# A change to a kernel

A Trainium2 kernel in raw Bass. Each change is traced through the code before it is run; then its result is given, and at the end why.

## The inputs

From the reference program:

~~~python
kernel_name = 'mk_decoder_preln_d2_seqx_r4_0f6842'
~~~

The reference program's inputs, by name, type and shape:

~~~text
x: float32 [32, 256, 256]
ctx_1024: float32 [32, 256, 256]
_lenS2: int32 [32]
L0_attn_wq: float32 [256, 256]
L0_attn_wk_a: float32 [64, 256]
L0_attn_wk_b: float32 [256, 64]
L0_attn_wv_a: float32 [64, 256]
L0_attn_wv_b: float32 [256, 64]
L0_attn_wo: float32 [256, 256]
L0_xattn_Wq: float32 [1024, 256]
L0_xattn_bq: float32 [1024]
L0_xattn_Wk: float32 [1024, 256]
L0_xattn_bk: float32 [1024]
L0_xattn_Wv: float32 [1024, 256]
L0_xattn_bv: float32 [1024]
L0_xattn_Wo: float32 [256, 1024]
L0_xattn_bo: float32 [256]
L0_ffn_w_router: float32 [256]
L0_ffn_W1: float32 [256, 1024]
L0_ffn_b1: float32 [1024]
L0_ffn_W2: float32 [1024, 256]
L0_ffn_b2: float32 [256]
L1_attn_Wq: float32 [256, 256]
L1_attn_bq: float32 [256]
L1_attn_Wk: float32 [256, 256]
L1_attn_bk: float32 [256]
L1_attn_Wv: float32 [256, 256]
L1_attn_bv: float32 [256]
L1_attn_Wo: float32 [256, 256]
L1_attn_bo: float32 [256]
L1_xattn_Wq: float32 [256, 256]
L1_xattn_Wk: float32 [256, 256]
L1_xattn_Wv: float32 [256, 256]
L1_xattn_Wo: float32 [256, 256]
L1_ffn_weight: float32 [256, 256]
L1_ffn_alpha: float32 [1]
L1_ffn_bias: float32 [256]
~~~

## The kernel

This version passes the check below. Parts that the changes do not touch are left out, as marked.

~~~python
import numpy as np
import concourse.bass as bass
from concourse import mybir
from contextlib import ExitStack
F32 = mybir.dt.float32
BF16 = mybir.dt.bfloat16
I32 = mybir.dt.int32
ALU = mybir.AluOpType
ACT = mybir.ActivationFunctionType
AX = mybir.AxisListType
P = 128
B, S, D = 32, 256, 256
H, HD = 16, 16
XD = 64
FF = 1024
NT = S // P
ND = D // P
HT = P // HD
PAIRS = H // 2
KEEP = int(S * (1.0 - 0.9))
CAP = S // 2
NJ, NU = 16, 16
QUADS = NJ // 2
EPS = 1e-5
BIG = 2.0 ** 64
FAR = 2.0 ** 100
NEG = -(2.0 ** 68)
ROUNDS = (KEEP + 7) // 8
assert KEEP % 8 == 1 and ROUNDS == 4
WEIGHTS = {
    "wq0": [P, ND, D], "wq0s": [P, ND, D], "wlat": [P, ND, P], "wkb": [P, D], "wkbs": [P, D],
    "ropec": [P, D], "ropes": [P, D], "ident": [P, P], "wvb": [P, D], "wo0": [P, ND, D], "hmask": [P, 2], "sel": [P, QUADS, P],
    "xwq": [P, ND, H * XD], "xwk": [P, ND, H * XD], "xwv": [P, ND, H * XD], "xwo": [P, 8, D],
    "xb": [XD, 3, H], "xbo": [P, D], "wrt": [P, ND, P], "w1": [P, ND, FF], "b1": [P, FF // P],
    "w2": [P, FF // P, D], "b2": [1, D],
    "swq": [P, ND, D], "swk": [P, ND, D], "swv": [P, ND, D], "swo": [P, ND, D],
    "sbq": [P, ND], "sbk": [P, ND], "sbv": [P, D], "sbo": [P, D],
    "cwq": [P, ND, D], "cwk": [P, ND, D], "cwv": [P, ND, D], "cwo": [P, ND, D],
    "wt": [P, ND, D], "alpha": [P, 1], "fbias": [P, D],
    "lower": [P, NT, S], "iota": [P, S], "groupq": [8, NJ * H * NU], "groupk": [8, NJ * H * NU],
    "keyid": [P, NT],
}
FIRST = list(WEIGHTS)[:12]
def runs(text):
    return "".join(t[0] * int(t[1:] or 1) for t in text.split())
ORDER_START = {
    "pe": runs("m21 s m99"), "act": runs("m99"), "dve": runs("m20 s m99"), "pool": runs("m99"),
}
ORDER_FIRST = {
    "pe": runs("""
        h4 m h4 m h2 m h m h m h2 m h2 m2 h2 m2 h m3 h m h m h3 m2 h3 m2 h2 m h m h3 m2 h2 m h3 m3 h t m h m h m h m h m2 h13 m h5 t h t h t
        h t m h2 t m h2 m h m h m t h2 m t h t h t h m2 h t2 h t2 h m t h m t h t2 h m h2 m t h4 t2 m t h2 m h m t h3 t m2 t h t m h m t m h
        m2 t h m t h t m h m2 t h t m t m2 t m t h m t h m t h t h2 t h9 t h"""),
    "act": runs("""
        m h12 m h3 m h m h2 m h m h17 t h2 m h5 m2 h5 m h m h5 m h m h5 m2 h6 m2 h6 m2 h m h m h m2 h m h m h m h12 t h2 t5 h t2 h4 m t2 m
        t2 h4 m2 h m t h m h3 t4 h2 t h3 t h t3 h3 t h t h2 t2 h t3 h2 t2 h3 t4 h3 t h t h4 t h t h t h5 t h t4 h2 t h3 m t h t2 m h5 t2 h
        t2 m2 t h5 t m2 h m t3 h m t m t3 h m t m h m t m2 h t h t3 m t m t3 m2 t3 m t4 h m t h3 t h4 t"""),
    "dve": runs("""
        h t h2 m h m13 h m5 h m h14 m3 h4 m h11 t m h t h t h m3 t12 m t m t2 m t2 m t3 h m2 t m t4 h2 m t3 h t h m t m t h m2 h t3 h t h m
        t m3 t h t3 h t h t4 h3 t2 h t18 h3 m2 h m h7 t3 h2 t m h t"""),
    "pool": runs("""
        h m h3 m3 h8 m h t h2 t h2 t h t h m2 t15 h t3 h t h t5 h t m t2 h t3 h2 t3 h t15 h4 t"""),
}
ORDER_LAST = {
    "pe": runs("""
        h2 t h c2 t h t h t h t h c h t h c h3 c t c2 h t c h t h t h m h t h c2 h t c2 t2 c h c2 t h2 c2 t c t c t c2 t c2 h2 t c t c2 t c
        h2 c2 t c m h c h2 m2 t c h t h2 t m c m h c h2 t m2 h t m t h m t m h m c m h t h2 m h2 m t m2 t m2 t m2 h m h m t m t h t h2 m t
        m2 h3 t h t h4 m h2 m2 h c h t m t m h t m t c2 t h3 c h2 t c h3 t2 h2 t h2 c t h t h t c h t c3 t h c t h t2 h2 c t c h4 c2 t h t c
        t c h c t c2 h t2 h2 t h c2 t h3 t c2 t c h t h c h t h c2 h c t h t h c t c t h t h t c2 h c t h2 t h8 c h c t c t c t c t c h t c2
        t3 c t2 c t2 c t2 c t c t c t2 c2 t c5 t c t2 c3 t c2 t c t2 c t c2 t4 c3 t3 c t5 c15 t c18"""),
    "act": runs("""
        h c h3 c t c h t4 m t2 h2 t2 h2 t2 h4 c t2 h3 c h t h t h t3 h t h t h2 t h t2 h4 t3 h2 t h t h3 t3 c h4 c t2 c2 t2 c t c t h4 t c3
        t3 h c t c t c t2 c2 t h t h3 c2 h t c t h c t c h4 t h t c m t2 m h m h2 t h3 t h t m2 h2 c t h3 t h t4 h3 t h2 t h t h c t2 h2 t3
        h m h t m2 t m t m t2 m2 t m t m h t m h m h t2 m h m2 h t h m t h m4 h t h c h t5 m c h t h2 t2 c h t c h t h3 t h t h2 t h t h t2
        h t h2 t h2 t3 h4 t2 h t3 h2 t h2 t3 h4 t2 h2 t h t h t2 h4 t3 h c t h5 t2 c h c t h5 t c t c t2 c2 h t c2 h t4 h2 t h2 c t h c t h3
        t2 h2 t2 h c2 t2 c h3 t h2 t c h c t2 h t h t c2 t h t c t h t h t3 c t4 h t h c h2 t h c h c h t c3 t9 h t22 c t4 c2 t2 c2 t3 c t2
        c3 t2 c t c2 t c2 t c t2 c t4 c2 t2 c t3 c t12 c t6 c t4 c2 t c17 t c7"""),
    "dve": runs("""
        t h2 c3 t m t c2 t h2 m t9 m c2 t c2 t5 c t2 c2 t c t c3 h c5 t3 h t2 h t4 h t3 h t6 h t4 h t h t h m c3 t3 h t3 c3 h2 c t2 m h t m
        c h c t m5 h m h t m4 t m4 t7 h3 t2 h t h8 t4 c h2 c t c t h t2 m3 t c m h2 t2 h t11 c t c2 t7 c2 t c t c2 h t c2 t c3 t h c h c2 t2
        h2 t3 h t3 h3 t6 h t h t5 h t2 h t2 h t2 h t h t7 c t c t c t2 h4 c4 h3 t h2 t h2 t c t2 h c3 h c2 h t3 c4 t c2 t2 c t2 c t8 h t c2
        t5 c t c2 t4 c2 t c t24 c3 t3 c t c t c t2 c t4 c t4 c t5 c5 t c24"""),
    "pool": runs("""
        c2 t c h t2 h2 t h m t12 c m t3 m h t11 h t4 h t3 h c3 h t4 h t h2 t m t5 h t h t c t2 h t2 c2 h t h t h t12 h t6 h c t3 h t3 h t3 h
        t6 h t3 h t3 h t h t8 h3 c5 t c t20 c t12 h t9 c2 t c t8 c t2 c7"""),
}
ORDER = {
    "pe": runs("""
        h3 c t c t h c t c t c h c2 t c h t h2 c h c h t h c h c h t h t c t c h2 c h c t c h c2 h t c t c t h c2 m h t h c2 h c h c2 h2 t c
        h t c t c h3 c t m h2 t h t2 c h2 m c m2 t h m2 t h2 m t m2 t h2 m h m t h m h m t m t m t m4 t m3 c h t m h t m3 t m2 h m h t m h t
        m t m h4 t h4 t h c t h3 c t h t c t c2 t m c h2 c2 h t h2 c2 h t h2 c h t h c t h c t h c2 h t c h t c h c2 t c h t c2 h2 c2 t h2
        c3 t h2 c t h c t h2 c t h c h2 t h m t c t c h2 m2 t m h m2 h2 t m t m h2 m t m h2 m2 t h t m t m t m2 t m3 h m3 t m t h m3 t m h
        m2 h t m h t m t m h4 t h4 t h c h t h2 c t h c t c t c h c2 t c h t h c h2 c h t h c h c h t h t c t c h2 c h c t c h c h c t c t c
        t h c2 h t h c2 h c2 h c m h2 t c h t c t c h2 c t m h3 t h t2 c h2 m c m2 t h m2 t h m h t m h t m h m h m h t m h m t m t m t m5 t
        c m2 h t m h t m3 t m h m2 h t m h t m t m h4 t h4 t h c h3 c t2 h t c t c2 m t c2 h2 c h2 t h c2 h t h2 c h t h c t h c t h c h c t
        c h t c h c2 t c h c t c h2 c2 t h c3 t h3 c t h c t h c h t h c h2 t h m t c t c h2 m2 t m h m2 h2 m t m h t h m t m h2 m2 t h t m
        t m t m2 t m4 h m2 t m t h m3 t m h m2 h t m h t m t m h5 c h t h2 t h t h"""),
    "act": runs("""
        h2 c h t c h c h t h c t2 h t2 c h t5 h t h2 t h3 m t h2 t2 h t h2 t h t h2 t c2 h2 c t2 h2 t c2 h t h t2 c h2 t c2 t h2 t h2 c t c2
        h t h3 t c3 h4 t c h t h2 c t h3 c t c h t c h2 t h3 t h t c t h4 t h t3 h m t h2 t h3 t c h t h t h3 m4 t4 h2 t2 h t h t h t h2 t4
        m t m t m2 t m2 t m t c m2 t4 m2 t h m3 h t3 m2 t m2 h t h t m t h t m h t h2 c h c t h t h t c t3 h t3 c h t h t h7 t3 h2 t2 h3 t2
        h t h2 c t h2 t c2 h t h c2 t h2 t c t c t m t h2 t c h4 t c3 h4 t2 c3 h2 t h2 c t3 h t c h5 c2 h t c h t h4 t3 h c h5 t4 h t h m h
        t h c h3 t m t2 h m h m t m t h3 t2 h t2 h3 t3 h2 t5 m t m t m t2 m4 t2 m2 t2 m2 t h m3 t h t2 m2 t m h m t h m t2 h t m h t h c h2
        t h c h2 c t h t c t4 h c h t4 h t h2 t h3 t h t h3 t m t h t h t h2 t c2 h t h t h2 c t c2 t h t c h t h2 t c2 t h2 t h2 c t c t c
        h4 t c3 h4 t2 c h c h2 t h3 c t c h t c h t h4 t c h t2 h4 t h t3 h m t h2 t h3 t c t h2 t h2 m4 t3 h t h2 t h t h t h t h t h t4 m
        t m2 t c m2 t m2 t2 m2 t4 m2 h t m3 h t3 m2 t m2 t h2 t m t h t m h t h2 t h c h2 t h c t c t2 h t2 c h t3 h t h6 t3 h t h4 t3 h t h
        c t h3 c2 t h t h c2 t h2 t3 c m c t h2 t c h4 t c3 h4 t c t c2 h2 t h2 c t4 c h6 c2 h t c h t h4 t h t2 c h5 t4 h t h m t c h4 t h
        t2 m h2 m2 t m t h t h3 t h t2 h2 t h t h t6 m t m t2 m t m4 t2 m2 t2 m2 t h m3 h t3 m h m t m t m h m t2 h t m h t h2 t c"""),
    "dve": runs("""
        c2 t h c h t c t2 c h2 t c4 m c2 t4 c t c t2 c2 t c3 t c3 t2 m t8 m t2 h t3 h2 t h t h t h t4 h2 t c3 m h t h t h t c t c h c t c t2
        h2 t4 c t2 m2 h m2 h m2 t m4 t m3 t m2 t m t4 h t2 h2 t2 h t5 h t2 c h6 m h2 m2 t2 m t2 h3 c t c t2 c h c t2 h c3 m c t c2 t2 c3 t c
        t4 c6 t13 m h t2 h2 m t h2 t4 h2 t3 h m h t c3 t h t2 c h c h c t c h t4 c h t3 h t m3 t m2 h m3 t m4 t m2 t m t2 m t3 h t h2 t2 h
        t7 h t h6 m2 h m t m h t3 h c2 t h c t2 h2 c t c h t c3 m c3 t c t3 c t2 c t c t c3 t c3 t7 m t3 h m t5 h2 t h t2 h2 t3 h t h t c3 h
        m t h t h c t c t h c t c h t2 h t4 c t h2 m2 t m4 t m4 t m5 t m t6 h t h2 t3 h t5 h t h6 c m3 t h m t3 c h2 c2 h t2 h t c h t h t
        c3 m c t c2 t2 c2 t c t c t3 c6 t12 h m t2 h2 t m t h t2 h t2 h2 t3 h m h t c3 t h2 t2 c2 h c t c t2 h t2 h t c t2 h t m4 t m4 h t
        m4 t m t2 m3 t3 h t2 h t h t h t7 h t h6 m3 h t3 m h t h2 t c"""),
    "pool": runs("""
        c2 t h t2 c h2 t h t6 c t2 m t9 h2 t m t2 m h t h t3 h c t c t2 c t2 h t2 h t h t4 m t3 h c h t3 m t6 h2 t c2 t3 h2 t3 h t3 c t6 h
        t5 m t h t h m t3 h t2 h c2 t h c t7 h2 t4 m t3 h2 t2 c t h t6 c t2 h t m t h c h t3 h t3 c t9 h t3 h m h t3 m t2 h t c t c t h t2 h
        c t4 h2 t2 m t2 c t3 h2 m t9 h c2 t2 h t h t h t6 c t2 h t7 h t2 m t h t3 m h t h t2 c3 t2 h t4 h2 t h t5 m t3 h2 t3 h t5 c h t2"""),
}
LAPS = 4
FILL = {"t": ["00020100", "02010111", "00020101", "02010011"],
        "h": ["20111000100", "00211000000", "00121000100", "01111100000"],
        "c": ["00", "12", "21", "12"],
        "m": ["110", "010", "110", "010"]}
FILL_FIRST = {"t": ["02221000"],
        "h": ["21122000220", "22221000002"],
        "m": ["020", "100"]}
FILL_LAST = {"t": ["22200100", "22201000", "22222222"],
        "h": ["12000121000", "22222011000"],
        "c": ["10", "00", "12", "12"],
        "m": ["000"]}
COUNTS = dict(crs_ex=16, crs_k=1, crs_kT=1, crs_m3=1, crs_m3p=1, crs_nm=16, crs_on=2, crs_onT=1, crs_ont=1, crs_ot=2, crs_ott=1, crs_pv=8, crs_q=1,
              crs_qT=2, crs_rd=2, crs_s=16, crs_sp=4, crs_st=16, crs_v=1, crs_va=1, crs_x=1, crs_y=1, ctxA_in=16, ctxB_in=16, dveC=1,
              dveH=2, dveT=240, hm_ev=48, hm_ex=32, hm_nm=8, hm_o=8, hm_ot=8, hm_pn=8, hm_proj=12, hm_pt=8, hm_rr=8, hm_s=8, hm_tr=8,
              hm_vev=4, hm_vtr=4, hm_x2=1, hm_xb=1, hm_y=1, latT=1, lat_ps=1, len_in=16, lin_o=1, lin_xb=1, lin_y=1, ln0_rstd=1, ln0_stat=5,
              ln0_tr=1, ln0_xT=1, ln0_xn=2, ln1_rstd=1, ln1_stat=5, ln1_tr=1, ln1_xT=1, ln1_xn=2, ln2_rstd=1, ln2_stat=5, ln2_tr=1,
              ln2_xT=1, ln2_xn=2, ln3_rstd=1, ln3_stat=5, ln3_tr=1, ln3_xT=1, ln3_xn=2, ln4_rstd=1, ln4_stat=5, ln4_tr=1, ln4_xT=1,
              ln4_xn=2, ln5_rstd=1, ln5_stat=5, ln5_tr=1, ln5_xT=1, ln5_xn=2, mask_row=2, md_e=8, md_gate=1, md_h=2, md_hid=8, md_pickT=1,
              md_ptr=1, md_sel=1, md_selT=1, md_sps=1, md_srow=1, md_u=1, md_x3=2, md_xh=1, md_y=1, md_yff=1, mla_ex=16, mla_k=1, mla_kT=1,
              mla_m3=1, mla_m3p=1, mla_nm=16, mla_on=2, mla_onT=1, mla_ont=1, mla_ot=2, mla_ott=1, mla_pv=8, mla_q=1, mla_qT=2, mla_rd=2,
              mla_s=16, mla_sp=4, mla_st=16, mla_v=1, mla_va=1, mla_x=1, mla_y=1, sp_mul=16, sp_nm=16, sp_sc=16, sp_tk=16, sp_top=16,
              sp_xb=1, spa_ex=32, spa_k=1, spa_kT=2, spa_nm=16, spa_on=2, spa_onT=1, spa_ont=1, spa_ot=8, spa_ott=1, spa_pt=16, spa_pv=8,
              spa_q=1, spa_qT=4, spa_rd=2, spa_s=16, spa_tr=16, spa_v=1, spa_va=1, spa_x=1, spa_y=1, stored=16, x_in=16)
def program(nc, x_in, ctx_in, lens_in, w_in, out):
    es = ExitStack()
    with es:
        def sb(name, shape, dt=F32):
            return es.enter_context(nc.sbuf_tensor(name, shape, dt))
        def sem(name):
            return es.enter_context(nc.semaphore(name))
        skip = ("groupq", "groupk", "wt", "wq0s", "wkbs", "ropec", "ropes", "sel")
        w = {n: sb(n, shape) for n, shape in WEIGHTS.items() if n not in skip}
        weff = sb("weff", [P, ND, D])
        ones = sb("ones", [P, P])
        mask_lhs = sb("mask_lhs", [P, P], BF16)
        ident_b = sb("ident_b", [P, P], BF16)
        sel_b = sb("sel_b", [P, QUADS, P], BF16)
        sbq2 = sb("sbq2", [P, 2, ND])
        half_neg = sb("half_neg", [P, NT])
        bq8 = sb("bq8", [XD, H])
        tern = sb("tern", [P, 4])
        def banks(name, n):
            return [es.enter_context(nc.psum_tensor(f"{name}{i}", [P, 512], F32)) for i in range(n)]
        bankT, bankM, bankH = banks("bankT", 2), banks("bankM", 4), banks("bankH", 2)
        def norm_buffers(p):
            return dict(st=sb(p + "_st", [P, NT, 6]), mv=sb(p + "_mv", [P, NT, 2]), rs=sb(p + "_rs", [P, NT]),
                        xn=sb(p + "_xn", [P, NT, D]), xT=sb(p + "_xT", [P, ND, S]))
        xin = sb("xin", [P, NT, D])
        xa = sb("xa", [P, NT, D])
        x3b = sb("x3b", [P, NT, D])
        x4 = sb("x4", [P, NT, D])
        ctxA = sb("ctxA", [P, ND, S])
        ctxB = sb("ctxB", [P, ND, S])
        lnH, lnT, lnM = norm_buffers("lnH"), norm_buffers("lnT"), norm_buffers("lnM")
        def attention_buffers(p, ln):
            return dict(kT=sb(p + "kT", [P, ND, S]), q2=sb(p + "q2", [P, ND, 2, S]), va=sb(p + "va", [P, NT, H, 2 * HD]),
                        ot=sb(p + "ot", [P, 4, S]), on=ln["xn"], onT=ln["xT"], rd=sb(p + "rd", [P, 2, NT, HT]))
        bufM = attention_buffers("m_", lnM)
        bufM.update(nm=sb("m_nm", [P, NT, QUADS, 2]), res=sb("m_res", [P, NT, QUADS, 2]),
                    sp=sb("m_sp", [P, NT, 2, 32], BF16), m3=sb("m_m3", [P, 2 * S], BF16),
                    pT=[sb(f"m_pT{k}", [P, 2, 2 * S]) for k in range(2)])
        lnF = dict(st=sb("lnF_st", [P, NT, 6]), mv=sb("lnF_mv", [P, NT, 2]), rs=sb("lnF_rs", [P, NT]),
                   xn=bufM["pT"][0][:, 0, :].rearrange("p (t d) -> p t d", t=NT), xT=bufM["pT"][0][:, 1, :].rearrange("p (d s) -> p d s", d=ND))
        latT = lnF["xn"][:, 0, :]
        bufT = attention_buffers("t_", lnT)
        bufT.update(nm=sb("t_nm", [P, H, NT]), pr=sb("t_pr", [P, 2, NT, S]), pt=sb("t_pt", [P, 2, NT, S]))
        sc = sb("sc", [P, 3, NT, S])
        wk = sb("wk", [P, 2, NT, S])
        m8 = sb("m8", [P, 2, ROUNDS - 1, NT, 8])
        m8_last = sb("m8_last", [P, 2, NT, 16])
        mx0 = sb("mx0", [P, H, NT])
        taken = sp_ = bufT["pr"]
        xq_area = sb("xq_area", [P, NJ * H * NU])
        xk_area = sb("xk_area", [P, NJ * H * NU])
        xqT = xq_area[0:XD + 8, :].rearrange("p (g h u) -> p g (h u)", g=2 * NJ, h=H)
# ... lines 198 to 238 left out
        class Signals(dict):
            def __missing__(self, name):
                self[name] = sem(name)
                return self[name]
        g = Signals()
        with nc.Block() as block:
            @block.sync
            def _(sp):
                for n in FIRST:
                    sp.dma_start(w[n][:], w_in[n]).then_inc(s_w, 16)
                sp.dma_start(xin[:], x_in[0]).then_inc(g["x_in"], 16)
            @block.vector
            def _(dve):
# ... lines 252 to 255 left out
                nc.vector.memset(half_neg[:], -0.5).then_inc(s_set, 1)
                nc.vector.memset(m8_last[:], -BIG).then_inc(s_set, 1)
                nc.vector.memset(bufM["va"][:], 1.0).then_inc(s_set, 1)
                nc.vector.memset(bufT["va"][:], 1.0).then_inc(s_set, 1)
                dve.wait_ge(s_w, 16 * len(FIRST))
                for wt, ws, wide in ((w["wq0"], w["wq0s"], True), (w["wkb"], w["wkbs"], False)):
                    cos, sin = w["ropec"][:], w["ropes"][:]
                    if wide:
                        cos, sin = (a.unsqueeze(1).broadcast_to([P, ND, D]) for a in (cos, sin))
                    nc.vector.tensor_tensor(wt[:], wt[:], cos, ALU.mult).then_inc(s_rope, 1)
                    nc.vector.tensor_tensor(ws[:], ws[:], sin, ALU.mult).then_inc(s_rope, 1)
                dve.wait_ge(s_rope, 4)
                nc.vector.tensor_tensor(w["wq0"][:], w["wq0"][:], w["wq0s"][:], ALU.add).then_inc(s_rope, 1)
                nc.vector.tensor_tensor(w["wkb"][:], w["wkb"][:], w["wkbs"][:], ALU.add).then_inc(s_rope, 1)
                nc.vector.tensor_copy(ident_b[:], w["ident"][:]).then_inc(s_set, 1)
                nc.vector.tensor_copy(sel_b[:], w["sel"][:]).then_inc(s_set, 1)
                dve.wait_ge(s_set, 2)
                for r in range(0, P, 32):
                    one = nc.vector.memset(mask_lhs[r:r + 1, :], 1.0)
                one.then_inc(s_set, 1)
                dve.wait_ge(s_rope, 6)
                dve.wait_ge(s_set, 11)
        n0 = 11
        def load_others(sp):
            for n in others:
                sp.dma_start(w[n][:], w_in[n]).then_inc(s_w2, 16)
            sp.dma_start(xq_area[XD:XD + 8, :], w_in["groupq"]).then_inc(s_group, 16)
            sp.dma_start(xk_area[XD:XD + 8, :], w_in["groupk"]).then_inc(s_group, 16)
            sp.wait_ge(s_w2, 16 * len(others))
            sp.wait_ge(s_group, 32)
        def setup_pe(pe):
            pe.wait_ge(s_set, n0 + 1)
            nc.tensor.matmul(bankH[0][:, 0:1], ones[:], tern[:, 0:1], start=True, stop=True).then_inc(s_sum, 1)
            yield
        def setup_dve(dve):
            dve.wait_ge(s_w2, 16 * len(others))
            nc.vector.tensor_reduce(tern[:, 0:1], w["wt"][:], AX.XY, ALU.add,
                                    apply_absolute_value=True).then_inc(s_set, 1)
            nc.vector.tensor_scalar(bq8[:], w["xb"][:, 0, :], XD ** -0.5, None, ALU.mult).then_inc(s_set, 1)
            for j in range(2):
                nc.vector.tensor_scalar(sbq2[:, j, :], w["sbq"][:], w["hmask"][:, j:j + 1], None, ALU.mult).then_inc(s_set, 1)
            dve.wait_ge(s_sum, 1)
            nc.vector.tensor_scalar(tern[:, 1:2], bankH[0][:, 0:1], 1.0 / (D * D), 0.7, ALU.mult, ALU.mult).then_inc(s_set, 1)
            nc.vector.tensor_scalar(tern[:, 2:3], bankH[0][:, 0:1], 1.0 / (D * D), -0.7, ALU.mult, ALU.mult).then_inc(s_set, 1)
            dve.wait_ge(s_set, n0 + 6)
            nc.vector.tensor_scalar(weff[:], w["wt"][:], tern[:, 1:2], w["alpha"][:, 0:1], ALU.is_gt, ALU.mult).then_inc(s_set, 1)
            nc.vector.tensor_scalar(tern2[:], w["wt"][:], tern[:, 2:3], w["alpha"][:, 0:1], ALU.is_lt, ALU.mult).then_inc(s_set, 1)
            dve.wait_ge(s_set, n0 + 8)
            nc.vector.tensor_tensor(weff[:], weff[:], tern2[:], ALU.subtract).then_inc(s_set, 1)
            dve.wait_ge(s_set, n0 + 9)
            yield
        lap = {"n": 0}
        first, last = {}, {}
        def name_of(s):
            return next(n for n, x in g.items() if x is s)
        def owner(name):
            for letter, begins in (("c", ("crs_", "ln4_", "ln5_", "lin_", "len_in", "mask_row", "ctxB_in", "stored", "dveC")),
                                   ("m", ("mla_", "lat", "ln0_", "x_in", "ctxA_in")), ("h", ("hm_", "md_", "ln1_", "ln2_", "dveH")),
                                   ("t", ("sp_", "spa_", "ln3_", "dveT"))):
                if name.startswith(begins):
                    return letter
        def here(letter):
            return letter in first and first[letter] <= lap["n"] <= last[letter]
        def at(s, v):
            name = name_of(s)
            return s, v + (lap["n"] - first[owner(name)]) * COUNTS[name]
        def past(eng, *names):
            for n in names:
                o = owner(n)
                before = min(lap["n"], last[o] + 1) - first[o] if o in first else 0
                if before > 0:
                    eng.wait_ge(g[n], before * COUNTS[n])
        def fill(letter, place, to):
            table = {"loop": FILL, "first": FILL_FIRST, "last": FILL_LAST}.get(lap["of"], {})
            if letter in table:
                for _ in range(int(table[letter][lap["n"] - first[letter]][place])):
                    nc.tensor.matmul(to, w["xwq"][:, 0, 0:P], w["xwq"][:, 1, 0:P], start=True, stop=True)
        def ln_dve(dve, k, x, ln):
            for t in range(NT):
                nc.vector.bn_stats(ln["st"][:, t, :], x[:, t, :]).then_inc(g[f"ln{k}_stat"], 1)
            yield
            dve.wait_ge(*at(g[f"ln{k}_stat"], 2))
            for t in range(NT):
                nc.vector.bn_aggr(ln["mv"][:, t, :], ln["st"][:, t, :]).then_inc(g[f"ln{k}_stat"], 1)
        def ln_pool(pool, k, ln):
            yield
            pool.wait_ge(*at(g[f"ln{k}_stat"], 4))
            nc.gpsimd.tensor_scalar(ln["rs"][:], ln["mv"][:, :, 1], EPS, 1.0, ALU.add, ALU.mult).then_inc(g[f"ln{k}_stat"], 1)
            yield
            pool.wait_ge(*at(g[f"ln{k}_stat"], 5))
            nc.gpsimd.tensor_tensor(ln["rs"][:], ln["rs"][:], half_neg[:], ALU.pow).then_inc(g[f"ln{k}_rstd"], 1)
        def ln_dve2(dve, k, x, ln):
            dve.wait_ge(*at(g[f"ln{k}_rstd"], 1))
            for t in range(NT):
                nc.vector.tensor_scalar(ln["xn"][:, t, :], x[:, t, :], ln["mv"][:, t, 0:1], ln["rs"][:, t:t + 1],
                                        ALU.subtract, ALU.mult).then_inc(g[f"ln{k}_xn"], 1)
        def ln_pe(pe, k, ln, bank, free=None):
            yield
            pe.wait_ge(*at(g[f"ln{k}_xn"], 2))
            if free is not None:
                pe.wait_ge(*at(free, 1))
            for d in range(ND):
                for t in range(NT):
                    last = nc.tensor.transpose(bank[:, d * S + t * P:d * S + (t + 1) * P],
                                               ln["xn"][:, t, d * P:(d + 1) * P], w["ident"][:])
            last.then_inc(g[f"ln{k}_tr"], 1)
        def ln_act(act, k, ln, bank):
            yield
            act.wait_ge(*at(g[f"ln{k}_tr"], 1))
            nc.scalar.activation(ln["xT"][:].rearrange("p d s -> p (d s)"), bank[:], ACT.Copy).then_inc(g[f"ln{k}_xT"], 1)
        def project_T(bank, wt, xT, done):
            for e in range(ND):
                for d in range(ND):
                    last = nc.tensor.matmul(bank[:, e * S:(e + 1) * S], wt[:, d, e * P:(e + 1) * P], xT[:, d, :],
                                            start=(d == 0), stop=(d == ND - 1))
            last.then_inc(done, 1)
        def project_N(bank, xT, wt, done):
            for t in range(NT):
                for d in range(ND):
                    last = nc.tensor.matmul(bank[:, t * D:(t + 1) * D], xT[:, d, t * P:(t + 1) * P], wt[:, d, :],
                                            start=(d == 0), stop=(d == ND - 1))
            last.then_inc(done, 1)
        def strip(pr):
            return pr // 4, 32 * (pr % 4)
        def at_scores(n, b, bank, i, masked=False):
            m, t = i // 2, i % 2
            for x in range(2):
                if masked:
                    r = strip(2 * m + x)[1]
                    nc.tensor.matmul(bank[x][:], mask_lhs[r:r + 32, :], mrow[r:r + 32].rearrange("p t s -> p (t s)"), start=True, stop=False,
                                     skip_group_check=True)
            for j in range(2):
                for x in range(2):
                    e, r = strip(2 * m + x)
                    last = nc.tensor.matmul(bank[x][:, j * S:(j + 1) * S], b["q2"][r:r + 32, e, j, t * P:(t + 1) * P],
                                            b["kT"][r:r + 32, e, :], start=not masked, stop=True, skip_group_check=masked)
                    if j == 1:
                        last.then_inc(g[n + "_s"], 1)
        def scores_max(dve, n, b, banks, u):
            yield
            dve.wait_ge(*at(g[n + "_s"], u + 1))
            i, x = u // 2, u % 2
            nc.vector.tensor_reduce(b["nm"][:, i % 2, 2 * (i // 2) + x, :], banks[u % 4][:].rearrange("p (j s) -> p j s", j=2),
                                    AX.X, ALU.max, negate=True).then_inc(g[n + "_nm"], 1)
        def shift_split(pool, n, b):
            view = lambda t: t[:].rearrange("p t k j -> p t j k")
            part3 = lambda i: b["sp"][:, :, :, 0:3 * QUADS].rearrange("p t j (k i) -> p t j k i", i=3)[:, :, :, :, i]
            yield
            pool.wait_ge(*at(g[n + "_nm"], 2 * PAIRS))
            nc.gpsimd.tensor_copy(part3(0), view(b["nm"])).then_inc(g[n + "_sp"], 1)
            pool.wait_ge(*at(g[n + "_sp"], 1))
            nc.gpsimd.tensor_tensor(view(b["res"]), view(b["nm"]), part3(0), ALU.subtract).then_inc(g[n + "_sp"], 1)
            pool.wait_ge(*at(g[n + "_sp"], 2))
            nc.gpsimd.tensor_copy(part3(1), view(b["res"])).then_inc(g[n + "_sp"], 1)
            pool.wait_ge(*at(g[n + "_sp"], 3))
            nc.gpsimd.tensor_tensor(part3(2), view(b["res"]), part3(1), ALU.subtract).then_inc(g[n + "_sp"], 1)
        def shift_rows(pe, n, b, bank):
            yield
            pe.wait_ge(*at(g[n + "_sp"], 4))
            for j in range(2):
                for t in range(NT):
                    for r in range(0, P, 32):
                        last = nc.tensor.matmul(bank[r:r + 32, (2 * j + t) * P:(2 * j + t + 1) * P], b["sp"][:, t, j, :], ident_b[:],
                                                start=True, stop=True)
            last.then_inc(g[n + "_m3p"], 1)
        def shift_copy(act, n, b, bank):
            yield
            act.wait_ge(*at(g[n + "_m3p"], 1))
            nc.scalar.activation(b["m3"][:], bank[:], ACT.Copy).then_inc(g[n + "_m3"], 1)
        def at_scores_T(pe, n, b, bank, i):
# ... lines 426 to 430 left out
            elif i >= 2:
                pe.wait_ge(*at(g[n + "_ex"], 2 * i - 1))
            else:
                pe.wait_ge(*at(g[n + "_ex"], 1))
            for x in range(2):
# ... lines 436 to 442 left out
        def exps_T(act, n, b, bank, i, bias=None):
            c = i % 2
            for x in range(2):
                yield
                act.wait_ge(*at(g[n + "_st"], 2 * i + x + 1))
                if x == 0 and i >= 2:
                    act.wait_ge(*at(g[n + "_pv"], i - 1))
                if i == 0 and bias is not None:
                    act.wait_ge(*at(g["mask_row"], 2))
                nc.scalar.activation(b["pT"][c][:, x, :], bank[(0, 1, 3)[(2 * i + x) % 3]][:], ACT.Exp,
                                     bias=0.0 if bias is None else bias[:, c:c + 1]).then_inc(g[n + "_ex"], 1)
        def at_values_T(pe, n, b, bank, i):
            m, c = i // 2, i % 2
            yield
            pe.wait_ge(*at(g[n + "_ex"], 2 * i + 2))
            if i == 4:
                pe.wait_ge(*at(g[n + "_ot"], 1))
            for x in range(2):
                for j in range(2):
                    r = 32 * (2 * x + j)
                    last = nc.tensor.matmul(bank[r:r + 32, S * (m % 2):S * (m % 2 + 1)], b["va"][:, c, 4 * m + 2 * x + j, :],
                                            b["pT"][c][:, x, S * j:S * (j + 1)], start=(c == 0), stop=(c == 1))
            last.then_inc(g[n + "_pv"], 1)
        def at_copy_ot(act, n, b, bank, half):
            yield
            act.wait_ge(*at(g[n + "_pv"], 4 * (half + 1)))
            nc.scalar.activation(b["ot"][:, 2 * half:2 * half + 2].rearrange("p c s -> p (c s)"), bank[:], ACT.Copy).then_inc(g[n + "_ot"], 1)
        def at_transpose(pe, n, b, bank, u):
            yield
            pe.wait_ge(*at(g[n + "_ex"], 2 * (u + 1)))
            pe.wait_ge(*at(g["sp_sc"], min(H, 2 * (u // 2 + 1) + u % 2 + 1)))
            for c in range(NT):
                for j in range(2):
                    last = nc.tensor.transpose(bank[:, (2 * c + j) * P:(2 * c + j + 1) * P],
                                               b["pr"][:, u % 2, j, c * P:(c + 1) * P], w["ident"][:])
            last.then_inc(g[n + "_tr"], 1)
        def at_copy_pt(act, n, b, bank, u):
            yield
            act.wait_ge(*at(g[n + "_tr"], u + 1))
            if u >= 2:
                act.wait_ge(*at(g[n + "_pv"], u // 2))
            nc.scalar.activation(b["pt"][:, u % 2].rearrange("p c s -> p (c s)"), bank[:], ACT.Copy).then_inc(g[n + "_pt"], 1)
        def at_values(pe, n, b, bank, i):
            m, t = i // 2, i % 2
            yield
            pe.wait_ge(*at(g[n + "_pt"], 2 * i + 2))
            for c in range(NT):
                for x in range(2):
                    for j in range(2):
                        r = 32 * (2 * x + j)
                        last = nc.tensor.matmul(bank[r:r + 32, 0:P], b["va"][:, c, 4 * m + 2 * x + j, :],
                                                b["pt"][:, x, c, j * P:(j + 1) * P], start=(c == 0), stop=(c == NT - 1))
            last.then_inc(g[n + "_pv"], 1)
        def at_copy_step(act, n, b, bank, i):
            yield
            act.wait_ge(*at(g[n + "_pv"], i + 1))
            nc.scalar.activation(b["ot"][:].rearrange("p c s -> p (c s)")[:, i * P:(i + 1) * P], bank[:, 0:P], ACT.Copy).then_inc(g[n + "_ot"], 1)
        def at_out_pe1(pe, n, b, banks, copies):
            yield
            pe.wait_ge(*at(g[n + "_ot"], copies))
            for half in range(2):
                for q in range(4):
                    to = 2 * (q % 2) + q // 2
                    last = nc.tensor.transpose(banks[half][:, to * P:(to + 1) * P],
                                               b["ot"][:, 2 * half + q // 2, (q % 2) * P:(q % 2 + 1) * P], w["ident"][:])
            last.then_inc(g[n + "_ott"], 1)
        def at_out_dve(dve, n, b, banks):
            yield
            dve.wait_ge(*at(g[n + "_ott"], 1))
            view = lambda k: banks[k][:].rearrange("p (t h c) -> p t h c", t=NT, c=2 * HD)
            for half in range(2):
                nc.vector.reciprocal(b["rd"][:, half], view(half)[:, :, :, HD]).then_inc(g[n + "_rd"], 1)
            for half in range(2):
                yield
                dve.wait_ge(*at(g[n + "_rd"], half + 1))
                nc.vector.tensor_tensor(b["on"][:, :, half * P:(half + 1) * P].rearrange("p t (h c) -> p t h c", c=HD),
                                        view(half)[:, :, :, 0:HD],
                                        b["rd"][:, half].unsqueeze(3).broadcast_to([P, NT, HT, HD]), ALU.mult).then_inc(g[n + "_on"], 1)
        def at_out_pe2(pe, n, b, bank):
            yield
            pe.wait_ge(*at(g[n + "_on"], 2))
            for e in range(ND):
                for t in range(NT):
                    last = nc.tensor.transpose(bank[:, e * S + t * P:e * S + (t + 1) * P], b["on"][:, t, e * P:(e + 1) * P], w["ident"][:])
            last.then_inc(g[n + "_ont"], 1)
        def at_out_act(act, n, b, bank):
            yield
            act.wait_ge(*at(g[n + "_ont"], 1))
            nc.scalar.activation(b["onT"][:].rearrange("p e s -> p (e s)"), bank[:], ACT.Copy).then_inc(g[n + "_onT"], 1)
        def copy_q2(act, b, bank, ready, done, bias=None):
            yield
            act.wait_ge(*at(ready, 1))
            for j in range(2):
                if bias is None:
                    nc.scalar.activation(b["q2"][:, :, j, :], bank[:].rearrange("p (e s) -> p e s", e=ND), ACT.Identity,
                                         scale=w["hmask"][:, j:j + 1]).then_inc(done, 1)
                else:
                    for e in range(ND):
                        nc.scalar.activation(b["q2"][:, e, j, :], bank[:, e * S:(e + 1) * S], ACT.Identity,
                                             scale=w["hmask"][:, j:j + 1], bias=bias[:, j, e:e + 1]).then_inc(done, 1)
                        yield
        def copy_all(act, dst, bank, ready, done):
            yield
            act.wait_ge(*at(ready, 1))
            nc.scalar.activation(dst[:].rearrange("p e s -> p (e s)"), bank[:], ACT.Copy).then_inc(done, 1)
        def copy_values(act, n, b, bank):
            yield
            act.wait_ge(*at(g[n + "_v"], 1))
            nc.scalar.activation(b["va"][:, :, :, 0:HD], bank[:].rearrange("p (t h c) -> p t h c", t=NT, c=HD),
                                 ACT.Copy).then_inc(g[n + "_va"], 1)
        def add_rows(dve, out, bank, rows, ready, done):
            dve.wait_ge(*at(ready, 1))
            nc.vector.tensor_tensor(out[:].rearrange("p t d -> p (t d)"), bank[:], rows[:].rearrange("p t d -> p (t d)"), ALU.add).then_inc(done, 1)
        TURNS = ["v0", "v1", "v2", "ln", "v3", "q0", "t0", "q1", "t1", "q2", "t2", "q3", "t3", "k0", "k1", "k2", "k3"]
        def turn_read(n):
            kind, i = TURNS[n][0], int(TURNS[n][1]) if TURNS[n] != "ln" else 0
            if kind == "l":
                return g["ln1_xT"], 1
            if kind == "t":
                return g["hm_vev"], i + 1
            return g["hm_ev"], 4 * (4 * "vqk".index(kind) + i + 1)
        def tensor_h(pe):
            for n, what in enumerate(TURNS):
# ... lines 566 to 569 left out
                elif n == 1:
                    past(pe, "md_x3")
                else:
                    pe.wait_ge(*at(*turn_read(n - 2)))
                if what == "ln":
# ... lines 575 to 580 left out
                elif what[0] == "t":
                    v = int(what[1])
                    if v == 0:
                        pe.wait_ge(*at(g["hm_ev"], 16))
                    for i in range(8):
                        last = nc.tensor.transpose(bank[:, i * XD:(i + 1) * XD], xvT[:, v * 8 + i, :], w["ident"][0:XD, 0:XD])
                    last.then_inc(g["hm_vtr"], 1)
                else:
                    quad = int(what[1])
                    if what == "q0":
                        pe.wait_ge(*at(g["ln1_xT"], 1))
# ... lines 592 to 598 left out
            for s in range(QUADS + 3):
                if s >= 3:
# ... lines 601 to 603 left out
                    if q == 0:
                        pe.wait_ge(*at(g["hm_vev"], 4))
                    else:
                        pe.wait_ge(*at(g["hm_ot"], q))
                    for i in range(4):
# ... lines 609 to 657 left out
            for k in range(2):
                yield
                if k == 0:
                    pe.wait_ge(*at(g["md_selT"], 1))
                else:
                    pe.wait_ge(*at(g["md_pickT"], 1))
                for f in range(4):
# ... lines 665 to 680 left out
        def scalar_h(act):
            for k in range(12):
# ... lines 683 to 685 left out
                for hp in range(2):
# ... lines 687 to 690 left out
                    for o in range(2):
                        h = 4 * quad + 2 * hp + o
                        nc.scalar.activation(dst[0:XD, :, 8 * h:8 * h + 8].rearrange("p (j a) u -> p j a u", a=2),
                                             bankH[1 - TURNS.index("vqk"[which] + str(quad)) % 2][o * XD:(o + 1) * XD, hp * S:(hp + 1) * S].rearrange("p (a u j) -> p j a u", a=2, j=NJ),
                                             ACT.Identity, bias=bias[:, h:h + 1],
                                             scale=(XD ** -0.5 if which == 1 else 1.0)).then_inc(g["hm_ev"], 1)
                if k == 2:
                    yield from ln_act(act, 1, lnH, bankH[1 - TURNS.index("ln") % 2])
# ... lines 699 to 820 left out
        def tensor_t(pe):
# ... lines 822 to 834 left out
            for i in range(PAIRS):
                if i + 1 < PAIRS:
                    yield
                    if i == 0:
                        pe.wait_ge(*at(g["sp_sc"], 2))
                    else:
                        pe.wait_ge(*at(g["spa_ot"], i))
                    at_scores("spa", b, bankT, i + 1)
# ... lines 843 to 860 left out
            def raw(u):
                yield
                act.wait_ge(*at(g["spa_s"], u + 1))
                if u >= 3:
                    act.wait_ge(*at(g["sp_mul"], u - 2))
                nc.scalar.activation(sc[:, u % 3].rearrange("p t s -> p (t s)"), bankT[u % 2][:], ACT.Copy).then_inc(g["sp_sc"], 1)
# ... lines 867 to 882 left out
        def vector_t(dve):
# ... lines 884 to 895 left out
            for u in range(H):
# ... lines 897 to 904 left out
                for r in range(ROUNDS):
                    if r:
                        yield
                    for t in range(NT):
                        if r:
                            link.wait(n0 + 2 * NT * r - NT + 1 + t)
                        top = m8[:, k, r, t, :] if r < ROUNDS - 1 else m8_last[:, k, t, 7:15]
                        link.inc(nc.vector.max(top, src[:, t, :]))
                    for t in range(NT):
                        link.wait(n0 + 2 * NT * r + 1 + t)
                        take = m8[:, k, r, t, :] if r < ROUNDS - 1 else m8_last[:, k, t, 0:8]
                        m = nc.vector.match_replace(out=wk[:, k, t, :], in_to_replace=take, in_values=src[:, t, :], imm_value=-BIG)
                        if r == ROUNDS - 1 and t == NT - 1:
                            m.then_inc(g["sp_top"], 1)
                        else:
                            link.inc(m)
                    src = wk[:, k]
# ... lines 922 to 945 left out
        def tensor_at(pe, n, masked):
# ... lines 947 to 963 left out
            for i in range(9):
# ... lines 965 to 968 left out
                if i in (2, 6):
                    fill("c" if masked else "m", i // 4 + (not masked), bankM[2][:, S:S + P])
            yield from at_out_pe1(pe, n, b, [bankM[3], bankM[2]], 2)
            yield from at_out_pe2(pe, n, b, bankM[2])
        def scalar_at(act, n, bias=None):
            b = bufM
            yield from shift_copy(act, n, b, bankM[2])
            for i in range(8):
                yield from exps_T(act, n, b, bankM, i, bias)
                if i == 5:
                    yield from at_copy_ot(act, n, b, bankM[2], 0)
            yield from at_copy_ot(act, n, b, bankM[2], 1)
            yield from at_out_act(act, n, b, bankM[2])
        def vector_at(dve, n):
            for u in range(2 * PAIRS):
                yield from scores_max(dve, n, bufM, bankM, u)
            yield from at_out_dve(dve, n, bufM, [bankM[3], bankM[2]])
# ... lines 986 to 1005 left out
        def scalar_c(act):
            yield from copy_all(act, bufM["kT"], bankM[0], g["crs_k"], g["crs_kT"])
            yield from copy_values(act, "crs", bufM, bankM[1])
            yield from ln_act(act, 4, lnF, bankM[0])
            yield from copy_q2(act, bufM, bankM[1], g["crs_q"], g["crs_qT"])
            yield from scalar_at(act, "crs", keymask)
            yield from ln_act(act, 5, lnM, bankM[2])
# ... lines 1013 to 1037 left out
        def pool_c(pool):
            yield from ln_pool(pool, 4, lnF)
            yield from shift_split(pool, "crs", bufM)
            yield from ln_pool(pool, 5, lnM)
            yield
            pool.wait_ge(*at(g["ln5_xn"], 2))
            nc.gpsimd.tensor_tensor(x4[:], x4[:], w["fbias"][:].unsqueeze(1).broadcast_to([P, NT, D]), ALU.add).then_inc(g["lin_xb"], 1)
        def tensor_m(pe):
            b = bufM
            yield from ln_pe(pe, 0, lnF, bankM[0])
            yield
            pe.wait_ge(*at(g["ln0_xT"], 1))
            fill("m", 0, bankM[1][:, S:S + P])
            for d in range(ND):
                last = nc.tensor.matmul(bankM[1][:, 0:S], w["wlat"][:, d, :], lnF["xT"][:, d, :], start=(d == 0), stop=(d == ND - 1))
            last.then_inc(g["lat_ps"], 1)
            project_T(bankM[0], w["wq0"], lnF["xT"], g["mla_q"])
            yield
            pe.wait_ge(*at(g["latT"], 1))
            for e in range(ND):
                last = nc.tensor.matmul(bankM[1][:, e * S:(e + 1) * S], w["wkb"][:, e * P:(e + 1) * P], latT, start=True, stop=True)
            last.then_inc(g["mla_k"], 1)
            yield
            pe.wait_ge(*at(g["mla_qT"], 2))
            for t in range(NT):
                last = nc.tensor.matmul(bankM[0][:, t * D:(t + 1) * D], latT[:, t * P:(t + 1) * P], w["wvb"][:], start=True, stop=True)
            last.then_inc(g["mla_v"], 1)
            yield from tensor_at(pe, "mla", False)
            yield
            pe.wait_ge(*at(g["mla_onT"], 1))
            project_N(bankM[3], b["onT"], w["wo0"], g["mla_y"])
        def scalar_m(act):
            b = bufM
            yield from ln_act(act, 0, lnF, bankM[0])
            yield
            act.wait_ge(*at(g["lat_ps"], 1))
            nc.scalar.activation(latT, bankM[1][:, 0:S], ACT.Copy).then_inc(g["latT"], 1)
            yield from copy_q2(act, b, bankM[0], g["mla_q"], g["mla_qT"])
            yield from copy_all(act, b["kT"], bankM[1], g["mla_k"], g["mla_kT"])
            yield from copy_values(act, "mla", b, bankM[0])
            yield from scalar_at(act, "mla")
        def vector_m(dve):
            yield
            dve.wait_ge(*at(g["x_in"], 16))
            if here("c"):
                dve.wait_ge(*at(g["ln4_xn"], 2))
            yield from ln_dve(dve, 0, xin, lnF)
            yield
            if here("c"):
                dve.wait_ge(*at(g["crs_pv"], 8))
            ln_dve2(dve, 0, xin, lnF)
            yield from vector_at(dve, "mla")
            yield
            add_rows(dve, xin, bankM[3], xin, g["mla_y"], g["mla_x"])
        def pool_m(pool):
            yield from ln_pool(pool, 0, lnF)
            yield from shift_split(pool, "mla", bufM)
        def chain(eng, name):
            def link(ins):
                link.inc(ins)
                link.wait(link.n)
            def inc(ins):
                link.n += 1
                ins.then_inc(g[name], 1)
                return ins
            def wait(v):
                eng.wait_ge(*at(g[name], v))
            link.n = 0
            link.inc = inc
            link.wait = wait
            return link
        END = object()
        def laps(letter, make):
            for k in range(first[letter], last[letter] + 1):
                it, more = make(), True
                while more:
                    lap["n"] = k
                    more = next(it, END) is not END
                    yield
        def woven(name, eng, streams):
            order = {"start": ORDER_START, "first": ORDER_FIRST, "last": ORDER_LAST, "loop": ORDER}[lap["of"]]
            for letter in order[name]:
                if letter in streams:
                    next(streams[letter], END)
        def passes(which, **spans):
            lap["of"] = which
            first.clear()
            last.clear()
            batch = {}
            for k, (b, lo, hi) in spans.items():
                first[k], last[k], batch[k] = lo, hi, b
            n = max(last.values()) + 1
            start = which == "start"
            streams = lambda **all: {k: laps(k, v) for k, v in all.items() if k in first}
            with nc.Block() as block:
                @block.sync
                def _(sp):
                    for k in range(n):
                        lap["n"] = k
                        nth = lambda letter: batch[letter] + (k - first[letter])
                        if here("c"):
                            past(sp, "crs_k", "crs_v", "mask_row")
                            sp.dma_start(ctxB[:], ctx_in[nth("c")]).then_inc(g["ctxB_in"], 16)
                            sp.dma_start(lenb[:], lens_in[nth("c")]).then_inc(g["len_in"], 16)
                        if here("m"):
                            if here("h"):
                                sp.wait_ge(*at(g["hm_xb"], 1))
                                sp.wait_ge(*at(g["ln1_xn"], 2))
                            if not start:
                                sp.dma_start(xin[:], x_in[nth("m")]).then_inc(g["x_in"], 16)
                            if here("h"):
                                sp.wait_ge(*at(g["hm_proj"], 12))
                            sp.dma_start(ctxA[:], ctx_in[nth("m")]).then_inc(g["ctxA_in"], 16)
                            sp.wait_ge(*at(g["ctxA_in"], 16))
                        if here("c"):
                            sp.wait_ge(*at(g["lin_o"], 1))
                            sp.dma_start(out[nth("c")], x4[:]).then_inc(g["stored"], 16)
                            sp.wait_ge(*at(g["stored"], 16))
                    if start:
                        load_others(sp)
                @block.tensor
                def _(pe):
                    woven("pe", pe, streams(t=lambda: tensor_t(pe), h=lambda: tensor_h(pe), c=lambda: tensor_c(pe), m=lambda: tensor_m(pe)) | ({"s": setup_pe(pe)} if start else {}))
                @block.scalar
                def _(act):
                    woven("act", act, streams(t=lambda: scalar_t(act), h=lambda: scalar_h(act), c=lambda: scalar_c(act),
                                              m=lambda: scalar_m(act)))
                @block.vector
                def _(dve):
                    woven("dve", dve, streams(t=lambda: vector_t(dve), h=lambda: vector_h(dve), c=lambda: vector_c(dve),
                                              m=lambda: vector_m(dve)) | ({"s": setup_dve(dve)} if start else {}))
                @block.gpsimd
                def _(pool):
                    woven("pool", pool, streams(t=lambda: pool_t(pool), h=lambda: pool_h(pool), c=lambda: pool_c(pool), m=lambda: pool_m(pool)))
            with nc.Block() as block:
                @block.sync
                def _(sp):
                    sp.sem_clear(range(min(s.num for s in g.values()), max(s.num for s in g.values()) + 1))
        nb = out.shape[0]
        loops = (nb - 3) // LAPS
        rest = nb - loops * LAPS
        passes("start", m=(0, 0, 0))
        passes("first", m=(1, 0, 1), h=(0, 0, 1), t=(0, 1, 1))
        with nc.Fori(0, (loops - 1) * LAPS + 1, LAPS) as i:
            passes("loop", m=(i + 3, 0, LAPS - 1), h=(i + 2, 0, LAPS - 1), t=(i + 1, 0, LAPS - 1), c=(i, 0, LAPS - 1))
        spans = dict(h=(nb - rest + 2, 0, rest - 3), t=(nb - rest + 1, 0, rest - 2), c=(nb - rest, 0, rest - 1))
        if rest > 3:
            spans["m"] = (nb - rest + 3, 0, rest - 4)
        passes("last", **spans)
def layouts(inp):
    c = lambda a: np.ascontiguousarray(a)
    f = np.float32
    i = {k: np.asarray(v) for k, v in inp.items()}
    rows = lambda a, n=P: c(a.reshape(a.shape[0] // n, n, a.shape[1]).transpose(1, 0, 2))
    swap = np.arange(D) ^ 1
    head = np.arange(H, dtype=f)[:, None]
    inv = f(1.0) / f(10000.0) ** (np.arange(0, HD, 2, dtype=f) / f(HD))
# ... lines 1195 to 1198 left out
    ropes = np.repeat(sin * np.where(np.arange(D) % 2 == 0, -1.0, 1.0)[None, :], P, 0)
    padrow = lambda a, top: np.concatenate([a, np.zeros((P - a.shape[0], a.shape[1]), f)][:: 1 if top else -1], 0)
    wide = lambda v: c(np.broadcast_to(v[None, :], (P, v.shape[0])))
    cols = lambda v, n=P: c(v.reshape(-1, n).T)
    u8 = np.tile(np.arange(8), 2 * NJ * H)
# ... lines 1204 to 1224 left out
    }
    w = {k: c(v if v.dtype == f else v.astype(f)) for k, v in w.items()}
    x = c(i["x"].reshape(-1, NT, P, D).transpose(0, 2, 1, 3))
    ctx = c(i["ctx_1024"].reshape(-1, S, ND, P).transpose(0, 3, 2, 1))
    return w, x, ctx, c(np.broadcast_to(i["_lenS2"].reshape(-1, 1, 1), (i["_lenS2"].size, P, 1)))
def declare(nc, nb):
    ext = lambda n, s, dt, k="ExternalInput": nc.dram_tensor(n, tuple(s), dt, kind=k).ap()
    w_in = {n: ext("w_" + n, s, F32) for n, s in WEIGHTS.items()}
    x_in = ext("x_in", (nb, P, NT, D), F32)
    ctx_in = ext("ctx_in", (nb, P, ND, S), F32)
    lens_in = ext("lens_in", (nb, P, 1), I32)
    out = ext("out", (nb, P, NT, D), F32, "ExternalOutput")
    program(nc, x_in, ctx_in, lens_in, w_in, out)
def kernel(**inputs):
    import concourse.bacc as bacc
    from concourse.bass_utils import run_bass_kernel_spmd
    w, x, ctx, lens = layouts(inputs)
    arrays = {"w_" + k: v for k, v in w.items()}
    arrays.update(x_in=x, ctx_in=ctx, lens_in=lens)
    nc = bacc.Bacc("TRN2", target_bir_lowering=False, num_devices=1, dynamic_dma_scratch_size=1024)
    declare(nc, B)
    r = run_bass_kernel_spmd(nc, [arrays], core_ids=[0])
    y = r.results[0]["out"]
    return np.ascontiguousarray(y.transpose(0, 2, 1, 3).reshape(B, S, D))
~~~

## The check

Each version is built for the chip and then run in the instruction-level simulator with its race detector on. The run must end, and the outputs must be finite and agree with the reference within bounds. A version can fail by a data race, a semaphore race, a deadlock, NaN or inf, wrong values, a read of memory that it has not written, or a refusal by the build. The simulator fills memory that was never written with NaN and refuses most reads of bytes that still belong to an earlier tile. The race detector takes semaphore waits and drains, with what follows from them, as order. Queue order serves between TensorE's matmuls and transposes, except in the row-tile case below; on another engine it does not order a compute instruction's write after an earlier compute instruction's read, whatever the distance. It also counts as data races, when nothing orders them, two engines on one PSUM bank and 32-partition quadrant, reads included; two matmuls from different row tiles of one tiling mode into one bank and quadrant; and two Pool instructions in which different Q7 cores both read or both write the same 16 partitions, the cores being counted from each operand's start partition. A wait on an engine's compute instruction covers its earlier compute instructions. Most reads of SBUF or PSUM bytes last written under another tensor's name are refused, padding included.

## Change 1, to the kernel above

~~~diff
--- before.py
+++ after.py
@@ -119,7 +119,8 @@
         t5 m t h t h m t3 h t2 h c2 t h c t7 h2 t4 m t3 h2 t2 c t h t6 c t2 h t m t h c h t3 h t3 c t9 h t3 h m h t3 m t2 h t c t c t h t2 h
         c t4 h2 t2 m t2 c t3 h2 m t9 h c2 t2 h t h t h t6 c t2 h t7 h t2 m t h t3 m h t h t2 c3 t2 h t4 h2 t h t5 m t3 h2 t3 h t5 c h t2"""),
 }
-LAPS = 4
+PLANNED = 4
+LAPS = 28
 FILL = {"t": ["00020100", "02010111", "00020101", "02010011"],
         "h": ["20111000100", "00211000000", "00121000100", "01111100000"],
         "c": ["00", "12", "21", "12"],
@@ -328,7 +329,7 @@
         def fill(letter, place, to):
             table = {"loop": FILL, "first": FILL_FIRST, "last": FILL_LAST}.get(lap["of"], {})
             if letter in table:
-                for _ in range(int(table[letter][lap["n"] - first[letter]][place])):
+                for _ in range(int(table[letter][(lap["n"] - first[letter]) % len(table[letter])][place])):
                     nc.tensor.matmul(to, w["xwq"][:, 0, 0:P], w["xwq"][:, 1, 0:P], start=True, stop=True)
         def ln_dve(dve, k, x, ln):
             for t in range(NT):
@@ -1116,7 +1117,7 @@
                     yield
         def woven(name, eng, streams):
             order = {"start": ORDER_START, "first": ORDER_FIRST, "last": ORDER_LAST, "loop": ORDER}[lap["of"]]
-            for letter in order[name]:
+            for letter in order[name] * (LAPS // PLANNED if lap["of"] == "loop" else 1):
                 if letter in streams:
                     next(streams[letter], END)
         def passes(which, **spans):
~~~

### Trace

1. The hunks in order.
   - `LAPS` goes from 4 to 28, and `PLANNED = 4` is added. This touches `loops`, the `Fori`, all loop spans and the values that `at` and `past` make in the loop from lap 4 on.
   - `fill` takes its table row modulo the table length.
   - `woven` walks `order[name] * (LAPS // PLANNED)` in the loop, so 7 copies. No buffer, bank or operand is new.

2. Batches. With nb = 32, `loops = (32-3)//28 = 1` and `rest = 4`. Before, loops = 7 and rest = 4. `Fori(0, 1, 28)` makes one trip with i = 0. m covers 3..30, h 2..29, t 1..28 and c 0..27. "last" gets m at 31, h at 30..31, t at 29..31 and c at 28..31. Every batch is served once, and `i + 3` ends at 30. The split closes.

3. Fill. `FILL` has 4 rows per letter. At lap 27 the row is 3, and the string index `place` is unchanged. "first" h has laps 0..1 and 2 rows. "last" c has 4 laps and 4 rows. There is no index error, and the targets are the same.

4. Semaphore values. `at` adds `(lap - first) * COUNTS`. dveT ends at 240*28 = 6720, hm_ev at 1344, and DMA semaphores at 448, which is a multiple of 16. Nothing printed makes these values illegal.

5. Wraparound. Does a former block boundary hide a missing guard at lap 3 to 4? `past` computes `before = lap - first`, and the printed guards are relative to a lap, as they were for 0 to 1 and 2 to 3. Some reuse guards of h, t and c are left out. The printed ones hold at lap 4 as at lap 1.

6. Weaving. One letter is one `next` on `laps`. A generator with Y yields costs Y+1 letters per lap, and surplus letters return END harmlessly only once the whole stream is exhausted. Repetition is aligned only if each string holds exactly 4(Y+1) letters.

7. Pool, stream m. `ln_pool` has 2 yields and `shift_split` has 1, so 4 letters per lap and 16 per string. The pool ORDER rows hold 5, 6 and 5 m letters, which is 16. This one is aligned. The same method on ORDER_FIRST dve, m: 23 yields, 24 letters, 48 for two laps, and the string has 48.

8. Pool, stream c. `pool_c` is printed whole: 2 + 1 + 2 + 1 = 6 yields, so 7 letters per lap and 28 for four. The pool rows of ORDER hold:
   - row 1: 2+1+1+1+1+1+1+2+1 = 11;
   - row 2: 2+1+1+1+1+1+1+1 = 9;
   - row 3: 1+1+2+1+3+1 = 9.

   The total is 29. ORDER_LAST pool also gives 11+18 = 29. In the old code the 29th `next` met END. Now it advances lap 4, and each copy starts one step further ahead.

9. Steps of `pool_c`: 1 nothing; 2 waits ln4_stat 4; 3 ln4_stat 5; 4 crs_nm 16; 5 ln5_stat 4; 6 ln5_stat 5; 7 waits `ln5_xn` 2 and adds to x4.
   - Copy 1 opens `c2` with steps 1 and 2.
   - Copy 2 opens with 2 and 3.
   - Copy 4 opens with 4 and 5, so `crs_nm` and `ln5_stat` of lap 12 are awaited before most lap-12 letters of h, t and m on Pool.
   - Copy 7 opens with step 7 of lap 24, which waits ln5_xn at 24*2+2 = 50.

10. Can that be met? ln5 of lap 24 lies at the end of cross attention. DVE, ACT and PE reach it only through their own woven lists, where h and t items of the same lap come between. The h stream's ln1 and the t stream's ln3 need rstd signals, and the one printed producer is `ln_pool`, on Pool. Pool is one in-order queue and stands at the c wait, so its later h letters cannot issue. DVE then likely stops at a wait on Pool's work and never reaches c's ln5. That is a cycle.

11. Could the other engines drift alike? vector_c, tensor_c, vector_h and pool_h are left out in part, so their letter counts cannot be formed. One extra letter there is a much smaller part of a lap than 1/7: `vector_at` alone has 19 yields. Pool would still be nearly a lap ahead by copy 7.

12. Weighing. Splits, fill, spans and counts close. The surplus Pool c letter makes program order drift against the other queues, and every wait still names its right value. So the effect should be a standstill rather than a race or wrong data. The forecast is a deadlock in the middle copies of the long loop. The left-out streams leave some doubt.

Verdict before the run: it deadlocks (chance of passing: 27 in 100).

### Result

The version deadlocked.

~~~text
DeadlockException: Deadlock detected!
simulate(): machine quiescent with 42 timeline(s) still parked — deadlock:
  core 0 I-32536: parked on SemWait { wait: SyncWait { sync_type: semaphore, id: 223, ant_name: Some("crs_q"), wait_mode: sem_ge_imm, wait_value: Some(5), wait_reg: None }, receive_overhead_ns: 8 }
  core 0 I-3591: parked on SemWait { wait: SyncWait { sync_type: semaphore, id: 137, ant_name: Some("hm_xb"), wait_mode: sem_ge_imm, wait_value: Some(5), wait_reg: None }, receive_overhead_ns: 0 }
  core 0 I-47736: parked on SemWait { wait: SyncWait { sync_type: semaphore, id: 174, ant_name: Some("spa_v"), wait_mode: sem_ge_imm, wait_value: Some(5), wait_reg: None }, receive_overhead_ns: 7 }
[cut]
~~~

## Trying a fix

Step 8 found it: the 29th Pool `c` letter enters the next lap. In the cut message, `crs_q`, `hm_xb` and `spa_v` each await 5, lap 4, hence the second copy. The repeated `order[name]` must restart aligned, so each copy must stop each stream after `PLANNED` laps.

~~~diff
--- before.py
+++ after.py
@@ -1115,10 +1115,12 @@
                     lap["n"] = k
                     more = next(it, END) is not END
-                    yield
+                    yield not more
         def woven(name, eng, streams):
             order = {"start": ORDER_START, "first": ORDER_FIRST, "last": ORDER_LAST, "loop": ORDER}[lap["of"]]
-            for letter in order[name] * (LAPS // PLANNED if lap["of"] == "loop" else 1):
-                if letter in streams:
-                    next(streams[letter], END)
+            for _ in range(LAPS // PLANNED if lap["of"] == "loop" else 1):
+                done = dict.fromkeys(streams, 0)
+                for letter in order[name]:
+                    if letter in streams and done[letter] < PLANNED:
+                        done[letter] += next(streams[letter], END) is True
         def passes(which, **spans):
             lap["of"] = which
~~~

Each copy now ends at the same lap in every stream, and surplus letters are skipped as END skipped them before. Waits on earlier laps then name work in earlier copies. Open risks are reuse guards in left-out lines at the lap 3 to 4 boundary, where a barrier once stood, a left-out stream whose string is short by an empty step, and semaphore totals such as 6720. Printed guards go by lap through `past`, so passing is likely. Chance of passing: 82 in 100.

The patched version passed the check.

The pass confirms the realignment and, in the simulator, the 3 to 4 lap boundary and the counts; the patched version was not run on a chip. It cures the fault, keeps 28 laps and adds no wait. "must stop each stream" is too strong: streams rebuilt per copy would also serve. "name work in earlier copies" is false within a copy: lap 1 waits on lap 0 there. Reading `spa_v` as lap 4 guessed at a left-out wait.

## Why change 1 failed

The deciding rule comes from the code: a repeated order is sure to act as planned only if it brings every stream to the same lap at each copy's start. A shift need not deadlock, but it can put a wait ahead of work that the wait needs. With `LAPS = 4` the stream was exhausted when the surplus letter came, so `next` only met `END`; that protected the passing kernel. The part of the message that is shown names no wait of Pool's `c` stream, and the patch realigns every stream, so the run alone does not single out Pool; the letter count shows a surplus in its `c` stream, not that it is the only one. Surplus letters in streams left out may have added to the drift. In-order queues with unmet semaphore waits would hang a chip too (not run).

The trace in hindsight. The forecast of a deadlock was right, and step 8 decided it. Step 12 is false in "a deadlock in the middle copies of the long loop": the stop came already in the second copy. Step 9 names copies 2, 4 and 7 but passes over copy 2's third c letter, which is step 4 and waits for crs_nm 80 ahead of most of Pool's h and t work for lap 4. Step 10's cycle at lap 24 is never reached. Its hold-up by the Pool queue fits the message, but the exact chain rested on left-out lines. Step 11's comparison of drifts was a guess, and the stop does not need it. On step 4, the patched version passed with the same 28 laps of counts, so the simulator takes them; that shows nothing of a chip's ceiling.

To carry over. When a fixed issue order is repeated to cover more laps, count each stream's letters against laps times (yields + 1). A surplus that an exhausted generator used to swallow shifts every later copy forward, and a shortfall shifts it back, unless each copy is realigned.
